# A change to a kernel

A Trainium2 kernel in Tile for eight cores. Each change is traced through the code before it is run; then its result is given, and at the end why.

## The inputs

From the reference program:

~~~python
kernel_name = 'mk_adj_resnorm_d1_adj_r2_11efc2'
_drawn_inputs = setup_float32
def setup_float32(seed: int=0):
    np.random.seed(seed)
    _w = jnp.asarray
    def _rec_inputs():
        import jax
        import jax.numpy as jnp
        _gk = jax.random.key(0)
        x = -0.0005207 + 1.001 * jax.random.normal(jax.random.fold_in(_gk, 1), (4096, 256), jnp.float32)
        _w = (1.0 + jnp.arange(4096, dtype=jnp.float32)) ** (-0.5)
        _w = _w / _w.mean()
        _pij = jnp.clip(0.00195312 * _w[:, None] * _w[None, :], 0.0, 1.0)
        _a = jax.random.uniform(jax.random.fold_in(_gk, 2), (4096, 4096)) < _pij
        _af = _a.astype(jnp.float32)
        adj = _af
        return (x, adj)
    x, adj = _rec_inputs()
    def _L0_gnn_setup():
        import jax, jax.numpy as jnp
        import numpy as np
        N = 2048
        INPUT_DIM = 256
        KEY_DIM = 64
        OUT_DIM = 256
        N_HEADS = 8
        def _xavier_normal(key, shape, gain):
            fan_in, fan_out = (shape[-2], shape[-1])
            std = gain * (2.0 / (fan_in + fan_out)) ** 0.5
            return jax.random.normal(key, shape, dtype=jnp.float32) * std
        key = jax.random.key(0)
        kx, ka, kk, kq, kv, ko = jax.random.split(key, 6)
        gain = 2.0 ** 0.5
        node_matrix = jax.random.normal(kx, (N, INPUT_DIM), dtype=jnp.float32)
        adjacency_matrix = jax.random.randint(ka, (N, N), 0, 2).astype(jnp.float32)
        Wks = _xavier_normal(kk, (N_HEADS, INPUT_DIM, KEY_DIM), gain)
        Wqs = _xavier_normal(kq, (N_HEADS, INPUT_DIM, KEY_DIM), gain)
        Wvs = _xavier_normal(kv, (N_HEADS, INPUT_DIM, KEY_DIM), gain)
        Wo = _xavier_normal(ko, (N_HEADS, KEY_DIM, OUT_DIM), gain)
        return {'node_matrix': node_matrix, 'adjacency_matrix': adjacency_matrix, 'Wks': Wks, 'Wqs': Wqs, 'Wvs': Wvs, 'Wo': Wo}
    _L0_gnn_all = _L0_gnn_setup()
    _L0_gnn_in = {k: v for k, v in _L0_gnn_all.items() if k in ('Wks', 'Wqs', 'Wvs', 'Wo')}
    del _L0_gnn_all
    return {'x': x, 'adj': adj, 'L0_gnn_Wks': _L0_gnn_in['Wks'], 'L0_gnn_Wqs': _L0_gnn_in['Wqs'], 'L0_gnn_Wvs': _L0_gnn_in['Wvs'], 'L0_gnn_Wo': _L0_gnn_in['Wo']}
def setup_float32(seed=0):
    import zlib
    import numpy as np
    out = dict(_drawn_inputs(seed))
    spreads = {}
    factors = {}
    for name, (base, spread) in spreads.items():
        noise = np.random.default_rng([zlib.crc32(name.encode()), seed]).standard_normal(out[name].shape)
        drawn = base * np.exp(spread * noise) if base else spread * noise
        out[name] = jnp.asarray(drawn.astype(out[name].dtype))
    for name, factor in factors.items():
        out[name] = (out[name] * factor).astype(out[name].dtype)
    return out
def setup_inputs():
    return {k: jnp.asarray(v).astype(jnp.bfloat16) for k, v in setup_float32(0).items()}
~~~

## The kernel

This version passes the check below.

~~~python
import ml_dtypes
import numpy as np
import concourse.bass as bass
from concourse import mybir
dt = mybir.dt
ALU = mybir.AluOpType
ACTF = mybir.ActivationFunctionType
AX = mybir.AxisListType
BF, F32, I32, U32 = dt.bfloat16, dt.float32, dt.int32, dt.uint32
BIG = 1.0e16
BLOCKS = ((0, 512, 48), (512, 1024, 40), (1536, 1024, 32), (2560, 1024, 24), (3584, 512, 16))
NCAND = sum(b[2] for b in BLOCKS)
TAKE = (11, 8, 6, 5, 2)
NEAR = (30, 24, 20, 18, 12)
NNEAR = sum(NEAR) - 32
NREST = NCAND - 32
def input_shard_spec():
    return {}
def groups_of_rows():
    deg = np.minimum(256.0 / np.sqrt(1.0 + 8.0 * np.arange(512)), 256.0) + 1.0
    tot, cnt = np.zeros(32), np.zeros((32, 4), int)
    g, k = np.zeros(512, int), np.zeros(512, int)
    for n in range(512):
        free = [l for l in range(32) if cnt[l, n % 4] < 4]
        l = min(free, key=lambda i: (tot[i] + (16 - cnt[i].sum()) * 5.0, i))
        g[n], k[n] = l, cnt[l].sum()
        cnt[l, n % 4] += 1
        tot[l] += deg[n]
    return g, k
def constants():
    bf = ml_dtypes.bfloat16
    g, k = groups_of_rows()
    n = np.arange(512)
    ind = np.zeros((128, 4, 32), np.float32)
    ind[n % 128, n // 128, g] = 2.0 ** (k + 8)
    p = np.arange(128)
    sel = np.zeros((128, 4, 2, 8, 16), np.float32)
    for t in range(4):
        for lq in range(8):
            for kk in range(16):
                sel[p % 32 == 8 * t + lq, t, kk // 8, lq, kk] = 1
    msk = np.zeros((128, 4, 32), np.float32)
    msk[p, p // 32, :] = 1
    rep = np.zeros((128, 8, 8, 16), np.float32)
    for h in range(8):
        rep[p, p // 16, h, p % 16] = -BIG
    ident = np.eye(128, dtype=np.float32)
    bits = np.zeros((128, NCAND + 33), np.int32)
    o = 0
    om = NCAND + 1
    for (start, _, cap), take in zip(BLOCKS, TAKE):
        bits[:, o : o + cap] = 0x40000000 | start // 512
        bits[:, om : om + take] = start + 8 * (p // 32)[:, None]
        o, om = o + cap, om + take
    bits[:, :NCAND] |= (p // 32 << 3)[:, None]
    bits[:, NCAND] = 1 << (p % 8)
    q = 16 * g + k
    rows = np.zeros((128, 9, 4), np.int32)
    for core in range(8):
        rows[q % 128, core, q // 128] = 8 * n + core
    rows[q % 128, 8, q // 128] = n
    iota = np.arange(256).reshape(1, 256).astype(bf)
    places = np.broadcast_to(2.0 ** (np.arange(16, dtype=np.float32) + 8), (128, 16))
    first = np.concatenate([ind.reshape(128, -1).astype(bf), ident.astype(bf), rows.reshape(128, -1).view(bf)], 1)
    rest = np.concatenate([a.reshape(128, -1) for a in (sel, msk, rep, places)], 1).astype(bf)
    return first, rest, bits, iota
def kernel(tc, ins, outs):
    nc = tc.nc
    x, adj = ins["x"], ins["adj"]
    wk, wq, wv, wo = (ins["L0_gnn_" + n] for n in ("Wks", "Wqs", "Wvs", "Wo"))
    out = outs[0]
    c_first, c_rest, c_bits, c_iota = constants()
    d_first = nc.inline_tensor(c_first, name="c_first")
    d_rest = nc.inline_tensor(c_rest, name="c_rest")
    d_bits = nc.inline_tensor(c_bits, name="c_bits")
    d_iota = nc.inline_tensor(c_iota, name="c_iota")
    adj_n = adj[:, :].rearrange("(u p r) m -> r p u m", u=4, r=8)
    out_n = out[:, :].rearrange("(n r) d -> n (r d)", r=8)
    with tc.sbuf_pool(name="per", bufs=1) as per:
        first = per.tile([128, c_first.shape[1]], BF, name="first")
        rest = per.tile([128, c_rest.shape[1]], BF, name="rest")
        bits = per.tile([128, NCAND + 33], I32, name="bits")
        iota = per.tile([1, 256], BF, name="iota")
        nodes_q = per.tile([128, 4], I32, name="nodes_q")
        ones = per.tile([128, 32], BF, name="ones")
        eps = per.tile([128, 1], F32, name="eps")
        A = [per.tile([128, 4, cols], BF, name=f"A{b}") for b, (_, cols, _) in enumerate(BLOCKS)]
        xq = per.tile([128, 4, 256], BF, name="xq")
        GT = per.tile([128, 2, 32, 128], BF, name="GT")
        YT = per.tile([128, 2, 8, 512], BF, name="YT")
        wq_s = per.tile([128, 2, 8, 64], BF, name="wq_s")
        wk_s = per.tile([128, 2, 8, 64], BF, name="wk_s")
        wv_s = per.tile([128, 2, 8, 64], BF, name="wv_s")
        wo_s = per.tile([128, 4, 256], BF, name="wo_s")
        nc.vector.memset(ones[:], 1.0)
        nc.vector.memset(eps[:], 1e-5)
        nc.scalar.dma_start(out=first[:], in_=d_first[:, :])
        nc.sync.dma_start(out=iota[:], in_=d_iota[:, :])
        pid = nc.partition_id()
        nc.scalar.dma_start(out=bits[:], in_=d_bits[:, :])
        nc.scalar.preload_act_table_set("natural_log_exp_and_others")
        for b, (start, cols, _) in enumerate(BLOCKS):
            last = nc.sync.dma_start(out=A[b][:], in_=adj_n[bass.ds(pid, 1), :, :, start : start + cols])
        with tc.issue_after(last.ins):
            for w, ws in ((wk, wk_s), (wq, wq_s)):
                for c in range(2):
                    nc.sync.dma_start(out=ws[:, c, :, :], in_=w[:, c * 128 : (c + 1) * 128, :].rearrange("h d k -> d h k"))
            nc.sync.dma_start(out=rest[:], in_=d_rest[:, :])
            for c in range(2):
                nc.sync.dma_start(out=wv_s[:, c, :, :], in_=wv[:, c * 128 : (c + 1) * 128, :].rearrange("h d k -> d h k"))
            nc.sync.dma_start(out=wo_s[:], in_=wo[:, :, :].rearrange("(a b) k o -> (b k) a o", b=2))
        ind = first[:, 0:128].rearrange("p (u l) -> p u l", u=4)
        ident = first[:, 128:256]
        rows_i = first[:, 256:328].bitcast(I32).rearrange("p (r t) -> p r t", t=4)
        sel = rest[:, 0:1024].rearrange("p (t h f) -> p t h f", t=4, h=2)
        msk = rest[:, 1024:1152].rearrange("p (s r) -> p s r", s=4)
        rep = rest[:, 1152:2176].rearrange("p (l f) -> p l f", l=8)
        bit = bits[:, NCAND : NCAND + 1]
        rows = rows_i[:, 8, :].bitcast(U32)
        every = [per.tile([128, 8, 256], BF, name=f"every{t}") for t in range(4)]
        flags = per.tile([128, 8, 16], BF, name="flags")
        class Tail:
            def __init__(self, t, sb, pp):
                self.t, self.sb, self.pp = t, sb, pp
            def heads(self):
                t = self.t
                self.pz = self.pp.tile([128, 4, 128], F32, name="pz", tag="e", bufs=1)
                for a in range(4):
                    for b in range(2):
                        for c in range(2):
                            nc.tensor.matmul(self.pz[64 * b : 64 * b + 64, a, :], lhsT=wv_s[:, c, 2 * a + b, :], rhs=YT[:, c, 2 * a + b, 128 * t : 128 * t + 128], start=c == 0, stop=c == 1)
            def heads_out(self):
                self.ZT = self.sb.tile([128, 4, 128], BF, name="ZT", bufs=2)
                nc.scalar.copy(self.ZT[:], self.pz[:])
            def residual(self):
                self.po = self.pp.tile([128, 256], F32, name="po", tag="e", bufs=1)
                nc.tensor.matmul(self.po[:], lhsT=ident, rhs=xq[:, self.t, :], start=True, stop=False)
            def outputs(self):
                for a in range(4):
                    nc.tensor.matmul(self.po[:], lhsT=self.ZT[:, a, :], rhs=wo_s[:, a, :], start=False, stop=a == 3)
            def moments(self):
                st = self.sb.tile([128, 6], F32, name="bst", bufs=2)
                self.mv = self.sb.tile([128, 2], F32, name="mv", bufs=2)
                nc.vector.bn_stats(out=st[:], in_=self.po[:])
                nc.vector.bn_aggr(out=self.mv[:], in_=st[:])
            def root(self):
                self.rs = rs = self.sb.tile([128, 2], F32, name="rs", bufs=2)
                nc.scalar.activation(rs[:, 0:1], self.mv[:, 1:2], ACTF.Ln, bias=eps[:])
                nc.scalar.activation(rs[:, 1:2], rs[:, 0:1], ACTF.Exp, scale=-0.5)
            def norm(self):
                self.mine = self.sb.tile([128, 256], BF, name="mine", bufs=4)
                nc.vector.tensor_scalar(self.mine[:], self.po[:], self.mv[:, 0:1], self.rs[:, 1:2], ALU.subtract, ALU.mult)
        def send(t, mine, cc):
            cc.remote_dma_broadcast_einops(every[t][:], mine[:], remote_sem=cc.sems[t], repeat="R p f -> S p R f")
            cc.wait_inc(cc.sems[t], 16, acquire=[every[t][:]])
        stores = []
        def store(t):
            one = nc.gpsimd.indirect_dma_start(
                out=out_n, out_offset=bass.IndirectOffsetOnAxis(ap=rows[:, t : t + 1], axis=0), in_=every[t][:].rearrange("p r d -> p (r d)"), in_offset=None
            )
            for other in stores:
                tc.declare_no_dep(one.ins, other, reason="the tiles hold different rows")
            stores.append(one.ins)
        group = [list(range(8))]
        with tc.sbuf_pool(name="fast", bufs=1) as fs, tc.psum_pool(name="fastp", bufs=2) as pp:
            with tc.collective(replica_groups=group, shared_outs=[flags[:]] + [e[:] for e in every], sems=5) as cc:
                full = attention(tc, x, pid, A, nodes_q, rows_i, xq, GT, YT, wq_s, wk_s, ind, ident, iota, ones, sel, msk, rep, bit, bits, flags, fs, pp, cc, Tail, send, store)
        with tc.If(full > 0):
            dense(tc, x, A, GT, YT, ind, rest[:, 2176:2192], ident)
            with tc.sbuf_pool(name="again", bufs=1) as sb, tc.psum_pool(name="againp", bufs=2) as pp:
                with tc.collective(replica_groups=group, shared_outs=[e[:] for e in every], sems=4) as cc:
                    for t in range(4):
                        tl = Tail(t, sb, pp)
                        for stage in (tl.heads, tl.residual, tl.heads_out, tl.outputs, tl.moments, tl.root, tl.norm):
                            stage()
                        send(t, tl.mine, cc)
                stores.clear()
                for t in range(4):
                    store(t)
def attention(tc, x, pid, A, nodes_q, rows_i, xq, GT, YT, wq_s, wk_s, ind, ident, iota, ones, sel, msk, rep, bit, bits, flags, fs, pp, cc, Tail, send, store):
    nc = tc.nc
    ovf = fs.tile([128, 8], F32, name="ovf")
    idxM = fs.tile([128, 4, 32], U32, name="idxM")
    idxS = fs.tile([128, 16], U32, name="idxS")
    B4 = fs.tile([128, 4, 192], BF, name="B4")
    B0 = fs.tile([128, 512], BF, name="B0")
    cand = fs.tile([128, NCAND], F32, name="cand")
    ki = fs.tile([128, NCAND], I32, name="ki")
    km = fs.tile([128, 32], I32, name="km")
    kr = fs.tile([128, NREST], I32, name="kr")
    PSs = [fs.tile([128, 2, 128], BF, name=f"PS{i}") for i in range(4)]
    for t in PSs:
        nc.vector.memset(t[:], 0.0)
    for b, (start, cols, _) in enumerate(BLOCKS):
        for u in range(4):
            lo, hi = max(start, 1024 * u), min(start + cols, 1024 * u + 1024)
            if lo < hi:
                v = A[b][:, u, lo - start : hi - start].rearrange("p (n r) -> p n r", r=8)[:, :, bass.ds(pid, 1)]
                d = slice((lo - 1024 * u) // 8, (hi - 1024 * u) // 8)
                nc.vector.tensor_tensor(out=v, in0=v, in1=ident[:, d].unsqueeze(2), op=ALU.max)
        if b == 1:
            nc.vector.tensor_copy(out=nodes_q[:].unsqueeze(1), in_=rows_i[:, bass.ds(pid, 1), :])
            for t in range(4):
                nc.gpsimd.indirect_dma_start(out=xq[:, t, :], out_offset=None, in_=x[:, :], in_offset=bass.IndirectOffsetOnAxis(ap=nodes_q[:, t : t + 1].bitcast(U32), axis=0))
    srcs, keys, offs = [], [], []
    kim = fs.tile([128, 32], I32, name="kim")
    o = om = near = far = 0
    for b, (start, cols, cap) in enumerate(BLOCKS):
        n = cols // 4
        pw = pp.tile([128, 256], F32, name="pw", tag="a")
        av = A[b][:].rearrange("p u (a s e) -> p u s e a", s=4, e=8)
        io = iota[:].rearrange("p (e a) -> p e a", e=8)[:, :, 0 : n // 8]
        for s in range(4):
            nc.tensor.matmul(pw[32 * s : 32 * s + 32, 0:n], lhsT=ones[0:1, :], rhs=io, start=True, stop=False, tile_position=(0, 32 * s))
        for u in range(4):
            for s in range(4):
                keyed = nc.tensor.matmul(pw[32 * s : 32 * s + 32, 0:n], lhsT=ind[:, u, :], rhs=av[:, u, s, :, :], start=False, stop=u == 3, tile_position=(0, 32 * s))
        srcs.append(pw[:, 0:n])
        keys.append(fs.tile([128, n], F32, name=f"key{b}"))
        offs.append((o, om, near, far))
        o, om, near, far = o + cap, om + TAKE[b], near + NEAR[b] - TAKE[b], far + cap - NEAR[b]
    def rounds(b, lo, hi):
        o = offs[b][0]
        for r in range(lo, hi):
            m8 = cand[:, o + 8 * r - 8 : o + 8 * r]
            if r:
                nc.vector.match_replace(out=keys[b][:], in_to_replace=m8, in_values=srcs[b], imm_value=-1.0)
                srcs[b] = keys[b][:]
            nc.vector.max(out=cand[:, o + 8 * r : o + 8 * r + 8], in_=srcs[b])
    def take(b, dst, at, lo, hi, copy):
        o = offs[b][0]
        copy(ki[:, o + lo : o + hi], cand[:, o + lo : o + hi])
        nc.vector.scalar_tensor_tensor(dst[:, at : at + hi - lo], ki[:, o + lo : o + hi], 5, bits[:, o + lo : o + hi], ALU.logical_shift_left, ALU.bitwise_or)
    def close(b, copy):
        rounds(b, -(-TAKE[b] // 8), -(-NEAR[b] // 8))
        take(b, kr, offs[b][2], TAKE[b], NEAR[b], copy)
    for b in range(5):
        rounds(b, 0, -(-TAKE[b] // 8))
        o, om = offs[b][0:2]
        (nc.scalar.copy if b < 4 else nc.vector.tensor_copy)(kim[:, om : om + TAKE[b]], cand[:, o : o + TAKE[b]])
        if b < 3:
            close(b, nc.scalar.copy)
    m1 = fs.tile([128, 32], I32, name="m1")
    m2 = fs.tile([128, 32], I32, name="m2")
    nc.vector.tensor_scalar(m1[:], kim[:], 5, 7, ALU.logical_shift_right, ALU.bitwise_and)
    nc.vector.tensor_scalar(m2[:], kim[:], 31, 5, ALU.bitwise_and, ALU.logical_shift_left)
    nc.vector.tensor_tensor(out=m1[:], in0=m1[:], in1=bits[:, NCAND + 1 :], op=ALU.add)
    nc.vector.tensor_tensor(out=m1[:], in0=m1[:], in1=m2[:], op=ALU.add)
    nc.vector.transpose(out=idxM[:, 0, :], in_=m1[:].bitcast(U32))
    for b in (3, 4):
        close(b, nc.vector.tensor_copy)
    for b in range(5):
        o, om = offs[b][0:2]
        nc.vector.scalar_tensor_tensor(km[:, om : om + TAKE[b]], kim[:, om : om + TAKE[b]], 5, bits[:, o : o + TAKE[b]], ALU.logical_shift_left, ALU.bitwise_or)
    kn = fs.tile([128, NNEAR], F32, name="kn")
    sq = fs.tile([128, 32], F32, name="sq")
    sp = fs.tile([32, 64], I32, name="sp")
    krf, spf = kr[:].bitcast(F32), sp[:].bitcast(F32)
    src = krf[:, 0:NNEAR]
    for r in range(4):
        nc.vector.max(out=sq[:, 8 * r : 8 * r + 8], in_=src)
        if r < 3:
            nc.vector.match_replace(out=kn[:], in_to_replace=sq[:, 8 * r : 8 * r + 8], in_values=src, imm_value=0.0)
            src = kn[:]
    c3 = fs.tile([32, 4, 24], F32, name="c3")
    for s in range(4):
        nc.vector.tensor_copy(c3[:, s, :], sq[32 * s : 32 * s + 32, 8:32])
    c3v = c3[:].rearrange("p s r -> p (s r)")
    for q in range(4):
        nc.vector.max(out=spf[:, 32 + 8 * q : 40 + 8 * q], in_=c3v)
        nc.vector.tensor_copy(spf[:, 8 * q : 8 * q + 8], sq[32 * q : 32 * q + 32, 0:8])
        nc.vector.match_replace(out=c3v, in_to_replace=spf[:, 32 + 8 * q : 40 + 8 * q], in_values=c3v, imm_value=0.0)
    st = fs.tile([32, 2, 32], U32, name="st")
    nodes(nc, fs, sp[:], 32, 64, "s", st[:])
    stv = st[:].rearrange("p a (x y) -> p a x y", y=2)
    for par in range(2):
        for hi in range(2):
            d = 64 * par + 32 * hi
            spilled = nc.vector.tensor_copy(out=idxS[d : d + 32, :], in_=stv[:, hi, :, par])
    def gather(idx, name, bufs):
        t = fs.tile([128, 256], BF, name=name, bufs=bufs)
        nc.gpsimd.indirect_dma_start(out=t[:], out_offset=None, in_=x[:, :], in_offset=bass.IndirectOffsetOnAxis(ap=idx, axis=0))
        return t
    pairs = [4, 5, 6, 7, 8, 9, 10, 11, 1, 2, 3, 12, 13, 14, 15]
    members = {pr: [2 * pr, 2 * pr + 1] for pr in pairs}
    xm, xs = {}, {}
    def main_rows(prs):
        for pr in prs:
            for l in members[pr]:
                xm[l] = gather(idxM[:, 0, l : l + 1], "xm", 30)
    def spill_rows(prs):
        for pr in prs:
            xs[pr] = gather(idxS[:, pr : pr + 1], "xs", 15)
    class Pair:
        def __init__(self, pr):
            self.pr, self.gs = pr, members[pr]
        def gather(self):
            main_rows([self.pr])
            spill_rows([self.pr])
        def rows(self):
            self.pt = pp.tile([128, 2, 3, 128], BF, name="ptx", tag="a")
            for c in range(2):
                for l in self.gs:
                    nc.tensor.transpose(self.pt[:, c, 2 * (l % 2), :], xm[l][:, c * 128 : c * 128 + 128], ident)
                nc.tensor.transpose(self.pt[:, c, 1, :], xs[self.pr][:, c * 128 : c * 128 + 128], ident)
        def rows_out(self):
            self.XT = fs.tile([128, 2, 3, 128], BF, name="XT", bufs=4)
            nc.scalar.copy(self.XT[:], self.pt[:])
        def scores(self):
            XTv = self.XT[:].rearrange("p c b r -> p c (b r)").rearrange("p c (g r) -> p c g r", g=2)
            self.ps = ps = pp.tile([128, 2, 192], F32, name="ps", tag="b")
            for l in self.gs:
                i = l % 2
                nc.tensor.matmul(ps[:, i, :], lhsT=GT[:, 0, l, :], rhs=XTv[:, 0, i, :], start=True, stop=False)
                m, q = (64, 0) if i else (0, 128)
                nc.tensor.matmul(ps[:, i, m : m + 128], lhsT=rep[:, l % 8, :], rhs=B4[:, l // 8, 0:128], start=False, stop=False, skip_group_check=True)
                nc.tensor.matmul(ps[:, i, q : q + 64], lhsT=rep[:, l % 8, :], rhs=B4[:, l // 8, 128:192], start=False, stop=False, skip_group_check=True)
                nc.tensor.matmul(ps[:, i, :], lhsT=GT[:, 1, l, :], rhs=XTv[:, 1, i, :], start=False, stop=True)
        def top(self):
            self.nm = fs.tile([128, 2], F32, name="nm", bufs=4)
            nc.vector.tensor_reduce(out=self.nm[:], in_=self.ps[:], axis=AX.X, op=ALU.max, negate=True)
        def exps(self):
            self.P = fs.tile([128, 2, 192], BF, name="P", bufs=4)
            self.sm = fs.tile([128, 2], F32, name="sm", bufs=4)
            for l in self.gs:
                i = l % 2
                nc.scalar.activation(self.P[:, i, :], self.ps[:, i, :], ACTF.Exp, bias=self.nm[:, i : i + 1], accum_out=self.sm[:, i : i + 1])
        def scale(self):
            P, sm = self.P, self.sm
            nc.vector.reciprocal(sm[:], sm[:])
            for l in self.gs:
                i = l % 2
                nc.vector.tensor_scalar(P[:, i, :], P[:, i, :], sm[:, i : i + 1], None, ALU.mult)
        def turn(self):
            self.pt = pp.tile([128, 3, 128], BF, name="ptp", tag="c", bufs=1)
            Pv = self.P[:].rearrange("p g r -> p (g r)")
            for i in range(3):
                nc.tensor.transpose(self.pt[:, i, :], Pv[:, 128 * i : 128 * i + 128], ident)
        def turn_out(self):
            self.PT = fs.tile([128, 2, 128], BF, name="PT", bufs=3)
            self.PS = PSs[self.pr % 4]
            nc.vector.tensor_copy(out=self.PT[:], in_=self.pt[:, 0:3:2, :])
            for l in self.gs:
                i = l % 2
                nc.vector.tensor_copy(out=self.PS[64 * i : 64 * i + 64, i, :], in_=self.pt[64 * i : 64 * i + 64, 1, :])
        def sums(self):
            self.py = pp.tile([128, 2, 2, 128], F32, name="py", tag="d", bufs=2)
            for l in self.gs:
                i = l % 2
                for c in range(2):
                    nc.tensor.matmul(self.py[:, i, c, :], lhsT=xm[l][:, c * 128 : c * 128 + 128], rhs=self.PT[:, i, :], start=True, stop=False)
                    nc.tensor.matmul(self.py[:, i, c, :], lhsT=xs[self.pr][:, c * 128 : c * 128 + 128], rhs=self.PS[:, i, :], start=False, stop=True)
        def sums_out(self):
            dst = YT[:, :, :, 32 * self.pr + 16 * 0:32 * self.pr + 32].rearrange("p c h (g k) -> p (c h) g k", k=16)
            src = self.py[:].rearrange("p g c (h k) -> p (c h) g k", k=16)
            (nc.vector.tensor_copy if self.pr % 2 else nc.scalar.copy)(dst, src)
    class Heavy:
        def __init__(self, l, n):
            self.l, self.n = l, n
        def gather(self):
            self.xg = [gather(idxM[:, i, self.l : self.l + 1], f"xg{self.l}{i}", 1) for i in range(self.n)]
        def rows(self):
            self.pt = pp.tile([128, 2, 4, 128], BF, name="ptx0", tag="a")
            for c in range(2):
                for i in range(self.n):
                    nc.tensor.transpose(self.pt[:, c, i, :], self.xg[i][:, c * 128 : c * 128 + 128], ident)
        def rows_out(self):
            self.XT = fs.tile([128, 2, 4, 128], BF, name="XT0", bufs=2)
            nc.scalar.copy(self.XT[:, :, 0 : self.n, :], self.pt[:, :, 0 : self.n, :])
        def scores(self):
            w = 128 * self.n
            self.pw = pp.tile([128, 512], F32, name="ps0", tag="b")
            self.ps = self.pw[:, 0:w]
            for c in range(2):
                nc.tensor.matmul(self.ps, lhsT=GT[:, c, self.l, :], rhs=self.XT[:, c, 0 : self.n, :], start=c == 0, stop=False)
            nc.tensor.matmul(self.ps, lhsT=rep[:, self.l, :], rhs=B0[:, 0:w], start=False, stop=True)
        def top(self):
            self.nm = fs.tile([128, 1], F32, name="nm0", bufs=2)
            nc.vector.tensor_reduce(out=self.nm[:], in_=self.ps, axis=AX.X, op=ALU.max, negate=True)
        def exps(self):
            self.sm = fs.tile([128, 1], F32, name="sm0", bufs=2)
            self.Pw = fs.tile([128, 512], BF, name="P0", bufs=2)
            self.P = self.Pw[:, 0 : 128 * self.n]
            nc.scalar.activation(self.P, self.ps, ACTF.Exp, bias=self.nm[:], accum_out=self.sm[:])
        def scale(self):
            nc.vector.reciprocal(self.sm[:], self.sm[:])
            nc.vector.tensor_scalar(self.P, self.P, self.sm[:], None, ALU.mult)
        def turn(self):
            self.pt = pp.tile([128, 4, 128], BF, name="ptp0", tag="c", bufs=1)
            for i in range(self.n):
                nc.tensor.transpose(self.pt[:, i, :], self.P[:, 128 * i : 128 * i + 128], ident)
        def turn_out(self):
            self.PT = fs.tile([128, 4, 128], BF, name="PT0", bufs=2)
            nc.vector.tensor_copy(out=self.PT[:, 0 : self.n, :], in_=self.pt[:, 0 : self.n, :])
        def sums(self):
            self.py = pp.tile([128, 2, 128], F32, name="py0", tag="d", bufs=2)
            for c in range(2):
                for i in range(self.n):
                    nc.tensor.matmul(self.py[:, c, :], lhsT=self.xg[i][:, c * 128 : c * 128 + 128], rhs=self.PT[:, i, :], start=i == 0, stop=i == self.n - 1)
        def sums_out(self):
            nc.scalar.copy(YT[:, :, :, 16 * self.l : 16 * self.l + 16].rearrange("p c h k -> p (c h) k"), self.py[:].rearrange("p c (h k) -> p (c h) k", k=16))
    with tc.issue_after(spilled.ins):
        pb = pp.tile([128, 4, 128], F32, name="pb", tag="c", bufs=1)
        spread(nc, fs, km[:], 128, 32, sel, msk, pb, "m")
        unset(nc, fs, pb[:], bit, B4[:, :, 0:128], [128, 4, 128], "m")
        pb = pp.tile([128, 4, 64], F32, name="pb2", tag="c", bufs=1)
        spread(nc, fs, sp[:], 32, 64, sel, None, pb, "s")
        unset(nc, fs, pb[:], bit, B4[:, :, 128:192], [128, 4, 64], "s")
    wkT = fs.tile([128, 4, 2, 128], BF, name="wkT")
    xqT = fs.tile([128, 2, 512], BF, name="xqT")
    QT = fs.tile([128, 4, 512], BF, name="QT")
    turn = [0]
    def bank(shape, dtype):
        turn[0] += 1
        return pp.tile(shape, dtype, name="pre", tag="bdbde"[turn[0] % 5], bufs=(2, 2, 2, 2, 1)[turn[0] % 5])
    def queries(t):
        pq = bank([128, 4, 128], F32)
        for a in range(4):
            for c in range(2):
                nc.tensor.matmul(pq[:, a, :], lhsT=wq_s[:, c, 2 * a : 2 * a + 2, :].rearrange("p a b -> p (a b)"), rhs=xqT[:, c, 128 * t : 128 * t + 128], start=c == 0, stop=c == 1)
        nc.scalar.mul(QT[:, :, 128 * t : 128 * t + 128], pq[:], 0.125)
    def gs(t):
        for c in range(2):
            for odd in range(2):
                d = 64 * odd
                pg = bank([128, 4, 128], F32)
                for j in range(4):
                    nc.tensor.matmul(pg[:, j, :], lhsT=wkT[d : d + 64, j, c, :], rhs=QT[d : d + 64, j, 128 * t : 128 * t + 128], start=True, stop=True)
                nc.scalar.copy(
                    GT[:, c, 8 * t : 8 * t + 8, :].rearrange("p l (j o k) -> p o j l k", o=2, k=16)[:, odd, :, :, :], pg[:].rearrange("p h (l k) -> p h l k", k=16)
                )
    with tc.issue_after(keyed.ins):
        for c in range(2):
            pt = bank([128, 4, 128], BF)
            for a in range(4):
                nc.tensor.transpose(pt[:, a, :], wk_s[:, c, 2 * a : 2 * a + 2, :].rearrange("p a b -> p (a b)"), ident)
            nc.scalar.copy(wkT[:, :, c, :], pt[:])
        for c in range(2):
            pt = bank([128, 4, 128], BF)
            for t in range(4):
                nc.tensor.transpose(pt[:, t, :], xq[:, t, 128 * c : 128 * c + 128], ident)
            nc.scalar.copy(xqT[:, c, :], pt[:].rearrange("p t q -> p (t q)"))
        queries(1)
        queries(2)
        gs(1)
        queries(0)
        gs(2)
        queries(3)
        gs(0)
        gs(3)
    srt = fs.tile([128, 96], I32, name="srt")
    srtf = srt[:].bitcast(F32)
    flag = fs.tile([128, 16], BF, name="flag")
    kw = fs.tile([128, NREST], F32, name="kw")
    lim = float(np.array([0x40000000 | 1 << 13], np.int32).view(np.float32)[0])
    with tc.issue_after(spilled.ins):
        for r in range(3, 6):
            for b in range(3):
                if -(-NEAR[b] // 8) <= r < BLOCKS[b][2] // 8:
                    rounds(b, r, r + 1)
        for b in range(5):
            take(b, kr, NNEAR + offs[b][3], NEAR[b], BLOCKS[b][2], nc.vector.tensor_copy)
    def lists():
        src = krf
        for r in range(12):
            m8 = srtf[:, 8 * r : 8 * r + 8]
            nc.vector.max(out=m8, in_=src)
            yield
            if r < 11:
                nc.vector.match_replace(out=kw[:], in_to_replace=m8, in_values=src, imm_value=0.0)
                src = kw[:]
                yield
        nodes(nc, fs, srt[:], 128, 96, "x", idxM[:, 1:4, :])
        yield
    def masks():
        nc.scalar.copy(B0[:, 0:128], B4[:, 0, 0:128])
        ws = []
        for i in range(3):
            w = fs.tile([128, 2, 128], BF, name=f"wx{i}")
            wb = fs.tile([128, 2, 32], I32, name=f"wbx{i}")
            ws.append(w)
            for j in range(2):
                nc.vector.tensor_scalar(wb[:, j, :], srt[:, 32 * i : 32 * i + 32], 13 + 8 * j, 255, ALU.logical_shift_right, ALU.bitwise_and)
            yield
            for j in range(2):
                nc.vector.tensor_tensor(out=w[:, j, :].rearrange("p (s r) -> p s r", s=4), in0=wb[:, j, :].unsqueeze(1).to_broadcast([128, 4, 32]), in1=msk, op=ALU.mult)
            yield
        pb = pp.tile([128, 3, 128], F32, name="pb3", tag="c", bufs=1)
        for i in range(3):
            for j in range(2):
                nc.tensor.matmul(pb[:, i, :], lhsT=sel[:, 0, j, :], rhs=ws[i][:, j, :], start=j == 0, stop=j == 1)
        ua = fs.tile([128, 3, 128], I32, name="uax")
        nc.scalar.copy(ua[:], pb[:])
        yield
        nc.vector.tensor_scalar(ua[:], ua[:], bit, None, ALU.bitwise_and)
        yield
        nc.vector.tensor_scalar(B0[:, 128:512].rearrange("p (a b) -> p a b", a=3), ua[:], 0.0, None, ALU.is_equal)
        yield
    def overflow():
        for b, (_, _, cap) in enumerate(BLOCKS):
            o = offs[b][0] + cap
            nc.vector.tensor_scalar(ovf[:, b : b + 1], cand[:, o - 1 : o], 256.0, None, ALU.is_ge)
        yield
        left = fs.tile([128, 4], F32, name="left")
        nc.vector.match_replace(out=keys[4][:], in_to_replace=cand[:, NCAND - 8 :], in_values=keys[4][:], imm_value=-1.0)
        nc.vector.tensor_reduce(out=left[:, 0:1], in_=keys[4][:], axis=AX.X, op=ALU.max)
        nc.vector.tensor_scalar(ovf[:, 4:5], left[:, 0:1], 256.0, None, ALU.is_ge)
        yield
        nc.vector.tensor_reduce(out=left[:, 1:2], in_=krf[:, NNEAR:], axis=AX.X, op=ALU.max)
        nc.vector.match_replace(out=kn[:], in_to_replace=sq[:, 24:32], in_values=kn[:], imm_value=0.0)
        nc.vector.tensor_reduce(out=left[:, 2:3], in_=kn[:], axis=AX.X, op=ALU.max)
        nc.vector.tensor_tensor(out=left[:, 1:2], in0=left[:, 1:2], in1=left[:, 2:3], op=ALU.max)
        yield
        nc.vector.tensor_reduce(out=left[0:32, 3:4], in_=c3v, axis=AX.X, op=ALU.max)
        nc.vector.tensor_scalar(ovf[:, 5:6], srtf[:, 95:96], lim, None, ALU.is_ge)
        nc.vector.tensor_scalar(ovf[:, 6:7], left[:, 1:2], lim, None, ALU.is_ge)
        nc.vector.memset(ovf[:, 7:8], 0.0)
        nc.vector.tensor_scalar(ovf[0:32, 7:8], left[0:32, 3:4], lim, None, ALU.is_ge)
        nc.vector.memset(ovf[0:2, 7:8], 0.0)
        yield
        for s in range(4):
            nc.vector.tensor_scalar(ovf[32 * s : 32 * s + 2, 6:7], srtf[32 * s : 32 * s + 2, 64:65], lim, None, ALU.is_ge)
            nc.vector.memset(ovf[32 * s : 32 * s + 1, 6:7], 0.0)
        yield
        nc.vector.memset(flag[:], 0.0)
        nc.vector.tensor_reduce(out=flag[:, 0:1], in_=ovf[:], axis=AX.X, op=ALU.max)
        yield
    def background():
        yield from lists()
        yield from masks()
        yield from overflow()
    E = mybir.EngineType
    with tc.manual_schedule(engines={E.PE, E.Activation, E.DVE, E.Pool}):
        items = [Pair(pr) for pr in pairs[0:11]] + [Heavy(0, 4), Heavy(1, 3)] + [Pair(pr) for pr in pairs[11:15]]
        tails = {3: Tail(1, fs, pp), 7: Tail(2, fs, pp), 12: Tail(0, fs, pp), 16: Tail(3, fs, pp)}
        n = len(items)
        behind = background()
        def work(count):
            for _ in range(count):
                next(behind, None)
        main_rows(pairs[0:4])
        spill_rows(pairs[0:4])
        ahead = 5
        for k in range(-2, n + 8):
            it = lambda j: items[j] if 0 <= j < n else None
            if (j := k + ahead) >= 4 and (a := it(j)):
                a.gather()
            if t := tails.get(k - 5):
                t.heads_out()
            if t := tails.get(k - 6):
                t.moments()
            if t := tails.get(k - 7):
                t.norm()
            if a := it(k):
                a.scores()
            if a := it(k + 2):
                a.rows()
            if a := it(k - 4):
                a.sums_out()
            if a := it(k - 1):
                a.scale()
            work(1)
            if a := it(k):
                a.top()
            work(1)
            if a := it(k + 2):
                a.rows_out()
            if a := it(k - 2):
                a.turn()
            if a := it(k - 3):
                a.sums()
            if a := it(k):
                a.exps()
            if a := it(k - 2):
                a.turn_out()
            work(1)
            if t := tails.get(k - 4):
                t.heads()
            if t := tails.get(k - 5):
                t.residual()
                t.outputs()
            if t := tails.get(k - 6):
                t.root()
            if k == 14:
                cc.remote_dma_broadcast_einops(flags[:], flag[:], remote_sem=cc.sems[4], repeat="R p f -> S p R f")
                cc.wait_inc(cc.sems[4], 16, acquire=[flags[:]])
            if k == 15:
                send(1, tails[3].mine, cc)
                send(2, tails[7].mine, cc)
                store(1)
                store(2)
            if k == 16:
                fr = fs.tile([128, 1], BF, name="fr")
                nc.vector.tensor_reduce(out=fr[:], in_=flags[:, :, 0], axis=AX.X, op=ALU.max)
                pov = pp.tile([1, 1], F32, name="pov", tag="c", bufs=1)
                nc.tensor.matmul(pov[:], lhsT=fr[:], rhs=ones[:, 0:1], start=True, stop=True)
                ovi = fs.tile([1, 1], I32, name="ovi")
                nc.vector.tensor_copy(out=ovi[:], in_=pov[:])
            if k == 20:
                send(0, tails[12].mine, cc)
                store(0)
        send(3, tails[16].mine, cc)
        store(3)
    return nc.values_load(ovi[0:1, 0:1], min_val=0, max_val=128)
def nodes(nc, pool, keys, p, n, tag, dst):
    t1 = pool.tile([p, n], I32, name="t1" + tag)
    t2 = pool.tile([p, n], I32, name="t2" + tag)
    t3 = pool.tile([p, n], I32, name="t3" + tag)
    nc.vector.tensor_scalar(t1[:], keys, 7, 9, ALU.bitwise_and, ALU.logical_shift_left)
    nc.vector.tensor_scalar(t2[:], keys, 10, 7, ALU.logical_shift_right, ALU.bitwise_and)
    nc.vector.scalar_tensor_tensor(t3[:], keys, 0x3F8, t2[:], ALU.bitwise_and, ALU.bitwise_or)
    nc.vector.tensor_tensor(out=t1[:], in0=t1[:], in1=t3[:], op=ALU.add)
    nc.vector.transpose(out=dst.rearrange("p a l -> p (a l)"), in_=t1[:].bitcast(U32))
def spread(nc, pool, keys, p, n, sel, msk, dst, tag, ts=(0, 1, 2, 3)):
    wb = pool.tile([p, 2, n], I32, name="wb" + tag, bufs=2)
    nc.vector.tensor_scalar(wb[:, 0, :], keys, 13, 255, ALU.logical_shift_right, ALU.bitwise_and)
    nc.vector.tensor_scalar(wb[:, 1, :], keys, 21, 255, ALU.logical_shift_right, ALU.bitwise_and)
    if msk is None:
        w = pool.tile([p, 2, n], BF, name="w" + tag)
        nc.vector.tensor_copy(out=w[:], in_=wb[:])
    else:
        w = pool.tile([p, 2, 4 * n], BF, name="w" + tag, bufs=2)
        for i in range(2):
            nc.vector.tensor_tensor(
                out=w[:, i, :].rearrange("p (s r) -> p s r", s=4),
                in0=wb[:, i, :].unsqueeze(1).to_broadcast([p, 4, n]),
                in1=msk,
                op=ALU.mult,
            )
    for j, t in enumerate(ts):
        for i in range(2):
            nc.tensor.matmul(dst[:, j, :], lhsT=sel[0:p, t, i, :], rhs=w[:, i, :], start=i == 0, stop=i == 1)
def unset(nc, pool, src, bit, dst, shape, tag):
    a = pool.tile(shape, I32, name="ua" + tag)
    nc.scalar.copy(a[:], src)
    nc.vector.tensor_scalar(a[:], a[:], bit, None, ALU.bitwise_and)
    nc.vector.tensor_scalar(dst, a[:], 0.0, None, ALU.is_equal)
def dense(tc, x, A, GT, YT, ind, places, ident):
    nc = tc.nc
    with tc.sbuf_pool(name="dn", bufs=1) as dn, tc.psum_pool(name="dnp", bufs=2) as pp:
        X = dn.tile([128, 32, 256], BF, name="X")
        XT = dn.tile([128, 2, 4096], BF, name="dXT")
        nc.sync.dma_start(out=X[:], in_=x[:, :].rearrange("(c p) d -> p c d", p=128))
        perm = dn.tile([128, 4, 512], BF, name="perm")
        nc.vector.tensor_tensor(
            out=perm[:].rearrange("p u (l k) -> p (u l) k", k=16),
            in0=ind.rearrange("p u l -> p (u l)").unsqueeze(2).to_broadcast([128, 128, 16]),
            in1=places.unsqueeze(1).to_broadcast([128, 128, 16]),
            op=ALU.is_equal,
        )
        for a in A:
            nc.vector.tensor_scalar(a[:], a[:], -1.0, None, ALU.add)
        for half in range(2):
            for b in range(8):
                pt = pp.tile([128, 4, 128], BF, name="dpt")
                for i in range(4):
                    nc.tensor.transpose(pt[:, i, :], X[:, 4 * b + i, half * 128 : half * 128 + 128], ident)
                nc.vector.tensor_copy(out=XT[:, half, 512 * b : 512 * b + 512], in_=pt[:].rearrange("p a b -> p (a b)"))
        S = dn.tile([128, 4096], F32, name="dS")
        P = dn.tile([128, 4096], BF, name="dP")
        PT = dn.tile([128, 32, 128], BF, name="dPT")
        R = dn.tile([128, 4, 8, 16], BF, name="dR")
        mx8 = dn.tile([128, 8], F32, name="mx8")
        nm = dn.tile([128, 1], F32, name="dnm")
        sm = dn.tile([128, 1], F32, name="dsm")
        with tc.For_i(0, 32, 1) as l:
            sl = perm[:].rearrange("p u (l k) -> p u l k", k=16)[:, :, bass.ds(l, 1), :]
            for u in range(4):
                nc.vector.tensor_scalar(R[:, u, :, :], sl[:, u, :, :].to_broadcast([128, 8, 16]), BIG, None, ALU.mult)
            for b in range(8):
                a, o = next((A[i], 512 * b - s) for i, (s, w, _) in enumerate(BLOCKS) if s <= 512 * b < s + w)
                ps = pp.tile([128, 512], F32, name="dps")
                for c in range(2):
                    nc.tensor.matmul(ps[:], lhsT=GT[:, c, bass.ds(l, 1), :].rearrange("p a f -> p (a f)"), rhs=XT[:, c, 512 * b : 512 * b + 512], start=c == 0, stop=False)
                for u in range(4):
                    nc.tensor.matmul(ps[:], lhsT=R[:, u, :, :].rearrange("p h k -> p (h k)"), rhs=a[:, u, o : o + 512], start=False, stop=u == 3)
                nc.scalar.copy(S[:, 512 * b : 512 * b + 512], ps[:])
                nc.vector.reduce_max(out=mx8[:, b : b + 1], in_=ps[:], axis=AX.X)
            nc.vector.tensor_reduce(out=nm[:], in_=mx8[:], axis=AX.X, op=ALU.max, negate=True)
            nc.scalar.activation(P[:], S[:], ACTF.Exp, bias=nm[:], accum_out=sm[:])
            nc.vector.reciprocal(sm[:], sm[:])
            nc.vector.tensor_scalar(P[:], P[:], sm[:], None, ALU.mult)
            for b in range(8):
                pt = pp.tile([128, 4, 128], BF, name="dpt")
                for i in range(4):
                    nc.tensor.transpose(pt[:, i, :], P[:, (4 * b + i) * 128 : (4 * b + i + 1) * 128], ident)
                nc.vector.tensor_copy(out=PT[:, 4 * b : 4 * b + 4, :], in_=pt[:])
            py = pp.tile([128, 2, 128], F32, name="dpy")
            for c in range(2):
                for b in range(32):
                    nc.tensor.matmul(py[:, c, :], lhsT=X[:, b, c * 128 : c * 128 + 128], rhs=PT[:, b, :], start=b == 0, stop=b == 31)
            for c in range(2):
                nc.vector.tensor_copy(
                    out=YT[:, c, :, :].rearrange("p h (l k) -> p h l k", k=16)[:, :, bass.ds(l, 1), :],
                    in_=py[:, c, :].rearrange("p (h l k) -> p h l k", l=1, k=16),
                )
~~~

## The check

Each version is built for the chip and then run in the instruction-level simulator with its race detector on. The run must end, and the outputs must be finite and agree with the reference within bounds. A version can fail by a data race, a semaphore race, a deadlock, NaN or inf, wrong values, a read of memory that it has not written, or a refusal by the build. The simulator fills memory that was never written with NaN and refuses most reads of bytes that still belong to an earlier tile. Tile gives a tile its slot at its first write; tiles of one tag take their slots in the order in which the code first writes them, while other ready work may be reordered; a deadlock over slots is found when the kernel is built.

## Change 1, to the kernel above

~~~diff
--- before.py
+++ after.py
@@ -188,9 +188,6 @@
     ki = fs.tile([128, NCAND], I32, name="ki")
     km = fs.tile([128, 32], I32, name="km")
     kr = fs.tile([128, NREST], I32, name="kr")
-    PSs = [fs.tile([128, 2, 128], BF, name=f"PS{i}") for i in range(4)]
-    for t in PSs:
-        nc.vector.memset(t[:], 0.0)
     for b, (start, cols, _) in enumerate(BLOCKS):
         for u in range(4):
             lo, hi = max(start, 1024 * u), min(start + cols, 1024 * u + 1024)
@@ -325,9 +322,10 @@
             for l in self.gs:
                 i = l % 2
                 nc.scalar.activation(self.P[:, i, :], self.ps[:, i, :], ACTF.Exp, bias=self.nm[:, i : i + 1], accum_out=self.sm[:, i : i + 1])
+        def recip(self):
+            nc.vector.reciprocal(self.sm[:], self.sm[:])
         def scale(self):
             P, sm = self.P, self.sm
-            nc.vector.reciprocal(sm[:], sm[:])
             for l in self.gs:
                 i = l % 2
                 nc.vector.tensor_scalar(P[:, i, :], P[:, i, :], sm[:, i : i + 1], None, ALU.mult)
@@ -337,23 +335,20 @@
             for i in range(3):
                 nc.tensor.transpose(self.pt[:, i, :], Pv[:, 128 * i : 128 * i + 128], ident)
         def turn_out(self):
-            self.PT = fs.tile([128, 2, 128], BF, name="PT", bufs=3)
-            self.PS = PSs[self.pr % 4]
-            nc.vector.tensor_copy(out=self.PT[:], in_=self.pt[:, 0:3:2, :])
-            for l in self.gs:
-                i = l % 2
-                nc.vector.tensor_copy(out=self.PS[64 * i : 64 * i + 64, i, :], in_=self.pt[64 * i : 64 * i + 64, 1, :])
+            self.PT = fs.tile([128, 3, 128], BF, name="PT", bufs=3)
+            nc.vector.tensor_copy(out=self.PT[:], in_=self.pt[:])
         def sums(self):
             self.py = pp.tile([128, 2, 2, 128], F32, name="py", tag="d", bufs=2)
             for l in self.gs:
                 i = l % 2
                 for c in range(2):
-                    nc.tensor.matmul(self.py[:, i, c, :], lhsT=xm[l][:, c * 128 : c * 128 + 128], rhs=self.PT[:, i, :], start=True, stop=False)
-                    nc.tensor.matmul(self.py[:, i, c, :], lhsT=xs[self.pr][:, c * 128 : c * 128 + 128], rhs=self.PS[:, i, :], start=False, stop=True)
+                    d = slice(64 * i, 64 * i + 64)
+                    nc.tensor.matmul(self.py[:, i, c, :], lhsT=xm[l][:, c * 128 : c * 128 + 128], rhs=self.PT[:, 2 * i, :], start=True, stop=False)
+                    nc.tensor.matmul(self.py[:, i, c, :], lhsT=xs[self.pr][d, c * 128 : c * 128 + 128], rhs=self.PT[d, 1, :], start=False, stop=True)
         def sums_out(self):
             dst = YT[:, :, :, 32 * self.pr + 16 * 0:32 * self.pr + 32].rearrange("p c h (g k) -> p (c h) g k", k=16)
             src = self.py[:].rearrange("p g c (h k) -> p (c h) g k", k=16)
-            (nc.vector.tensor_copy if self.pr % 2 else nc.scalar.copy)(dst, src)
+            (nc.scalar.copy if self.pr % 3 == 0 else nc.vector.tensor_copy)(dst, src)
     class Heavy:
         def __init__(self, l, n):
             self.l, self.n = l, n
@@ -382,8 +377,9 @@
             self.Pw = fs.tile([128, 512], BF, name="P0", bufs=2)
             self.P = self.Pw[:, 0 : 128 * self.n]
             nc.scalar.activation(self.P, self.ps, ACTF.Exp, bias=self.nm[:], accum_out=self.sm[:])
+        def recip(self):
+            nc.vector.reciprocal(self.sm[:], self.sm[:])
         def scale(self):
-            nc.vector.reciprocal(self.sm[:], self.sm[:])
             nc.vector.tensor_scalar(self.P, self.P, self.sm[:], None, ALU.mult)
         def turn(self):
             self.pt = pp.tile([128, 4, 128], BF, name="ptp0", tag="c", bufs=1)
@@ -545,30 +541,32 @@
             it = lambda j: items[j] if 0 <= j < n else None
             if (j := k + ahead) >= 4 and (a := it(j)):
                 a.gather()
+            if a := it(k):
+                a.scores()
+            if a := it(k + 2):
+                a.rows()
+            if a := it(k - 4):
+                a.sums_out()
+            if a := it(k):
+                a.top()
+            if a := it(k - 1):
+                a.recip()
+            work(1)
+            if a := it(k - 1):
+                a.scale()
+            if a := it(k + 2):
+                a.rows_out()
+            if a := it(k - 2):
+                a.turn()
+            if a := it(k - 3):
+                a.sums()
             if t := tails.get(k - 5):
                 t.heads_out()
             if t := tails.get(k - 6):
                 t.moments()
             if t := tails.get(k - 7):
                 t.norm()
-            if a := it(k):
-                a.scores()
-            if a := it(k + 2):
-                a.rows()
-            if a := it(k - 4):
-                a.sums_out()
-            if a := it(k - 1):
-                a.scale()
             work(1)
-            if a := it(k):
-                a.top()
-            work(1)
-            if a := it(k + 2):
-                a.rows_out()
-            if a := it(k - 2):
-                a.turn()
-            if a := it(k - 3):
-                a.sums()
             if a := it(k):
                 a.exps()
             if a := it(k - 2):
~~~

### Trace

1. The diff, in order.
 - `PSs` (four [128,2,128] BF tiles, zeroed by memset) goes.
 - `Pair.recip` and `Heavy.recip` take over the reciprocal of `sm` from `scale`.
 - `turn_out` copies all of `pt` into `PT` [128,3,128], `bufs=3`, in place of `PT` plus `PS`.
 - `sums` reads `PT[:, 2 * i, :]` with K=128, then `xs[d]` against `PT[d, 1, :]` with K=64, into `py` (tag "d").
 - `sums_out` uses ScalarE when `pr % 3 == 0`, else VectorE.
 - In the loop, `top` moves before `recip` and `scale`, the three tail stages `heads_out`, `moments`, `norm` move after `sums`, and the second `work(1)` moves after them.

2. Does any name dangle? `PSs` was read only in the old `turn_out`, and `self.PS` only in the old `sums`; both are rewritten. `a.recip()` is called on `it(k - 1)`, which can be a Pair or a Heavy, and both classes define it. For item 0, `exps` at k=0 writes `sm`, `recip` at k=1 inverts it, and `scale` at k=1 uses it. One inversion per item remains.

3. Do the columns of `PT` still hold what `sums` expects? `P` is [128,2,192], flattened to 384. Block 0 is columns 0–127, the main rows of i=0. Block 1 is 128–255, made of `P[:,0,128:192]` and `P[:,1,0:64]`. Block 2 is `P[:,1,64:192]`. So `PT[:, 2 * i, :]` gives the main rows for i=0 and i=1. After the transpose, block 1 has i=0's spill weights on partitions 0–63 and i=1's on 64–127, which is `d`. The old `PS` put the same halves at the same partitions and zeros elsewhere, so dropping the zero half leaves the sum unchanged. `xs[pr][d]` takes the matching gathered rows. Values agree.

4. Are the K=64 operands legal? Both start at partition 0 or 64 and both are SBUF bf16; the output is 128 partitions from 0. The Trainium skill's TensorE page takes the row tile from where the operands start, at 0/32/64/96, so 64 is allowed. Nothing unwritten is read: the single `tensor_copy` fills all three blocks of `PT`, and `turn` writes all three of `pt`.

5. Accumulation in `py`: 2·2·128·4 = 2048 bytes, one bank. The order is i=0,c=0 full with start, then its K=64; c=1 full with start, then its K=64; then i=1 likewise. Does a start flag erase an open group? Each group closes before the next start, and its K=64 partner covers exactly the same 128 columns and 128 partitions. The later start clears the bits over the bank, not the data, and no finished region is accumulated onto again. Sound.

6. Could row tiles collide in that bank? The PSUM page says that different row tiles of one tiling mode may not write one bank × quadrant at once, and Tile gives TensorE pairs only queue order. Row tile 0 (partitions 0–63) is used in i=0, row tile 64 in i=1, same bank. The PE queue in `sums` is: F, r0, F, r0, F, r64, F, r64, where F uses all 128 rows. The closest r0 and r64 have an F between them. F needs rows 0–63, which r0 occupies, and rows 64–127, which r64 wants next; it shares rows with each. The TensorE page says matmuls start and complete in program order, and the overlap of row tiles it describes is between tiles on distinct row groups. So no two disjoint row tiles are adjacent. The next pair's r0 goes to the other "d" slot and again follows an F. This closes on the F matmuls, though it is the narrowest point in the diff.

7. Slots of `PT`: written at `turn_out(k-2)`, read at `sums(k-3)` one iteration later, before that iteration's `turn_out`. At most two are live against three. Space: 3·256 extra bytes against 4·512 removed, so it shrinks.

8. Tag "c" has one buffer, shared by `pb`, `pb2`, `ptp`, `ptp0`, `pb3` and `pov`. The second `work(1)` now lies between `turn` and `turn_out`; could `pb3` be asked for there? Count the steps: `lists` yields 12+11+1 = 24 times. `masks` has six yields for `w`, so steps 25–30, and `pb3` falls in step 31. Three steps per iteration from k=-2 make 31 = 3·10+1, the first `work` at k=8. That lies after k=7's `turn_out` and before k=8's `turn`. The `ua` copy on ScalarE is in the same step, so the slot frees for `turn`. `pov` is at the end of k=16, after `turn_out`. No cycle.

9. Background data: step 24 (`nodes` into `idxM[:, 1:4]`) is the third step at k=5. Heavy(0) is item 11, gathered at k=6. `B0` finishes at step 33, the third of k=8, and Heavy(0) scores at k=11. The `overflow` steps end at 39, the third of k=11, before the flag broadcast at k=14. None of this shifts iteration.

10. Loop reorder. At k: `scores(k)`, `top(k)`, later `exps(k)`: `nm` precedes its use. `scale(k-1)` follows `exps(k-1)` of the previous iteration; `turn(k-2)` needs `scale` from iteration k-1. Holds. `sums_out(k-4)` reads `py` from the previous iteration, and `sums(k-3)` comes later. At the first trips, k=-2 and -1, only `rows`, `rows_out` and background run, on items 0 and 1, gathered before the loop. At the last, k=24, no item is left in range.

11. Tails, tag "e", one buffer. Tail key 3: `heads` at k=7, `heads_out` at k=8, now after `sums` but still before `residual` writes `po`; `moments` and `root` at k=9, `norm` at k=10. Key 7 opens at k=11. Key 12: k=16 to 19; key 16: k=20 to 23. The sends at k=15 use norms from k=10 and 14, the send at k=20 one from k=19, the last one from k=23. `heads` at k=7 needs items 0–3 in `YT`; item 3's `sums_out` is at k=7, earlier in the body, on either engine.

12. Engine cycle check. PE's `residual` waits on ScalarE's `heads_out`, which waits on the previous iteration's `heads`; VectorE's `moments` waits on earlier `outputs`; ScalarE's `root`, after `exps`, waits on `moments` of the same iteration, ahead of it in the code. Every wait points backward in trace order.

13. `sums_out` engine swap: both engines may read PSUM and write SBUF, and the access patterns are the old ones. Its destination columns `32 * pr` differ per item.

14. Weighing: no step ends in a failure. The riskiest new access is the pair of different row tiles writing one `py` bank, closed by the K=128 matmul with `rhs=self.PT[:, 2 * i, :]` that stands before every K=64 one. The forecast is that the check is met.

Verdict before the run: it passes the check (chance of passing: 83 in 100).

### Result

The version failed with a data race.

~~~text
concourse.bass_interp.WorkerRaceCondition: Worker process crashed during simulation: 1 (exit code 1), 2 (exit code 1), 3 (exit code 1), 4 (exit code 1), 5 (exit code 1), 6 (exit code 1), 7 (exit code 1), 8 (exit code 1)
Worker 1 raised bass_rust.PsumBankConflict: PSUM bank conflict (core 0): PE WRITE(py_867) and the earlier PE WRITE(py_867) both use PSUM bank 3, partitions 0-31, and nothing orders them: the earlier instruction is PE instruction #612 and engine PE is only synchronized with PE instructions through #570. PSUM collision: two Tensor Engine matmuls from different row tiles (stationary operands at SBUF partitions 0 and 64, tiling mode 64x128) write the same PSUM bank quadrant (partitions 0-127 and 0-127) without ordering. The PE array runs different row tiles of one tiling mode concurrently; on trn2 [cut]
Prior Instruction I-871 :  PE Matmult out=[dt.float32@py_867_set+128:[[512, 128], [1, 128]]] in=[dt.bfloat16@PT_824_set+128:[[384, 64], [1, 128]], dt.bfloat16@xs_646_set+128:[[256, 64], [1, 128]]] start_tensor_calc=False stop_tensor_calc=True tile_size=(64, 128) tile_position=(0, 0) ldweights=False  layer=timed_kernel
Current Instruction I-873 :  PE Matmult out=[dt.float32@py_867_set+256:[[512, 128], [1, 128]]] in=[dt.bfloat16@PT_824_set+24704:[[384, 64], [1, 128]], dt.bfloat16@xs_646_set+16384:[[256, 64], [1, 128]]] start_tensor_calc=False stop_tensor_calc=True tile_size=(64, 128) tile_position=(64, 0) ldweights=False  layer=timed_kernel
Prior Instruction Traceback:
File "kernel.py", line 167, in kernel
full = attention(tc, x, pid, A, nodes_q, rows_i, xq, GT, YT, wq_s, wk_s, ind, ident, iota, ones, sel, msk, rep, bit, bits, flags, fs, pp, cc, Tail, send, store)
File "kernel.py", line 562, in attention
a.sums()
File "kernel.py", line 347, in sums
nc.tensor.ma
~~~

## Trying a fix

Step 6 names this pair of writers and wrongly dismisses it. I-871 is the K=64 matmul of `i=0, c=1`: row tile (0, 0), output at offset 128. I-873 is that of `i=1, c=0`: row tile (64, 0), offset 256. Both outputs lie in `py_867`, bank 3. Only the K=128 matmul of `i=1, c=0` stands between them; it carries no wait, so PE is synchronized only through #570 and #612 stays unordered. The new `xs[self.pr][d, ...]` and `PT[d, 1, :]` slices set this off, for `py` holds both values of `i`. The repair can give each row tile its own PSUM tile. Splitting `py` by `i` does so with the two slots of tag "d" and keeps the K=64 products. `gs` already allocates one bank per `odd`; no other printed place mixes them.

~~~diff
--- before.py
+++ after.py
@@ -339,15 +339,17 @@
             nc.vector.tensor_copy(out=self.PT[:], in_=self.pt[:])
         def sums(self):
-            self.py = pp.tile([128, 2, 2, 128], F32, name="py", tag="d", bufs=2)
+            self.py = [pp.tile([128, 2, 128], F32, name="py", tag="d", bufs=2) for _ in range(2)]
             for l in self.gs:
                 i = l % 2
                 for c in range(2):
                     d = slice(64 * i, 64 * i + 64)
-                    nc.tensor.matmul(self.py[:, i, c, :], lhsT=xm[l][:, c * 128 : c * 128 + 128], rhs=self.PT[:, 2 * i, :], start=True, stop=False)
-                    nc.tensor.matmul(self.py[:, i, c, :], lhsT=xs[self.pr][d, c * 128 : c * 128 + 128], rhs=self.PT[d, 1, :], start=False, stop=True)
+                    nc.tensor.matmul(self.py[i][:, c, :], lhsT=xm[l][:, c * 128 : c * 128 + 128], rhs=self.PT[:, 2 * i, :], start=True, stop=False)
+                    nc.tensor.matmul(self.py[i][:, c, :], lhsT=xs[self.pr][d, c * 128 : c * 128 + 128], rhs=self.PT[d, 1, :], start=False, stop=True)
         def sums_out(self):
-            dst = YT[:, :, :, 32 * self.pr + 16 * 0:32 * self.pr + 32].rearrange("p c h (g k) -> p (c h) g k", k=16)
-            src = self.py[:].rearrange("p g c (h k) -> p (c h) g k", k=16)
-            (nc.scalar.copy if self.pr % 3 == 0 else nc.vector.tensor_copy)(dst, src)
+            for i in range(2):
+                o = 32 * self.pr + 16 * i
+                dst = YT[:, :, :, o : o + 16].rearrange("p c h k -> p (c h) k")
+                src = self.py[i][:].rearrange("p c (h k) -> p (c h) k", k=16)
+                (nc.scalar.copy if self.pr % 3 == 0 else nc.vector.tensor_copy)(dst, src)
     class Heavy:
         def __init__(self, l, n):
~~~

Each bank now sees one row tile between evacuations, and its reuse waits for the copy out. The new risk is slots: a pair takes both of tag "d", but `sums_out(k - 4)` precedes `sums(k - 3)` in the same iteration, so both are free and no cycle forms. PSUM stays at eight banks. The copies have the form of `Heavy.sums_out`. What remains is a fault hidden behind the first, such as K=128 followed by row tile 64 in one bank. Chance of passing: 87 in 100.

The patched version passed the check.

The run confirms that splitting `py` by `i` removes the reported conflict, and that K=128 followed by row tile 64 in one bank passes the check; the patched version was not run on a chip. The patch cures the fault. It gives up the second "d" buffer between pairs, so a pair's `sums` waits for the previous item's `sums_out`, and each pair is copied out by two copies of half the size instead of one. No other printed place needs mending.

## Why change 1 failed

The rule that decides is in the message and on the Trainium skill's PSUM page: different row tiles of one tiling mode must not write one bank × quadrant at once, and software must synchronize them. Disjoint columns do not help, and for the checker a K=128 matmul between them is no synchronization. Before the change `PSs`, zeroed outside its half, kept every product in `sums` at K=128.

The page reports this collision as measured on chips. Whether a chip would collide here, with a full-array matmul between the two, was not run.

The trace in hindsight. Step 6 went wrong. It found the exact bank and pair, then closed with "no two disjoint row tiles are adjacent". It assumed that a K=128 matmul between them orders the two, drawing on the TensorE page's in-order completion. In-order completion is not the synchronization that the PSUM page asks for, and step 6 itself had cited that rule and that queue order is all that Tile gives here. The printed `d = slice(64 * i, 64 * i + 64)` with a single-bank `py` showed the breach before the run. Step 14 rested the pass on the same closing.

Step 9 also miscounts: three steps per iteration from k=-2 put step 39 third in k=10, not k=11. The flag send at k=14 is still later, so nothing follows from it. Step 10 is also inexact: at k=-1, `(j := k + ahead) >= 4` already holds with j=4, so `gather` of item 4 runs there too, which does no harm.

To carry over. When matmuls are narrowed to different row tiles of one tiling mode, such as K=64 at partitions 0 and 64, check that the row tiles do not write the same PSUM bank and quadrant unless a synchronization orders them; do not count a K=128 matmul queued between them as the required synchronization.
